# A change to a kernel

A Trainium2 kernel in raw Bass. Each change is traced through the code before it is run; then its result is given, and at the end why.

## The inputs

From the reference program:

~~~python
kernel_name = 'mk_recurrent_d1_jaxref_r8_65c235'
~~~

The reference program's inputs, by name, type and shape:

~~~text
L0_attn_X: float32 [8, 256, 256]
L0_attn_ln_w: float32 [256]
L0_attn_ln_b: float32 [256]
L0_attn_W_in: float32 [256, 768]
L0_attn_b_in: float32 [768]
L0_attn_W_out: float32 [256, 256]
L0_attn_b_out: float32 [256]
L0_ffn_gate_weight: float32 [8, 256]
L0_ffn_gate_up_proj: float32 [8, 1024, 256]
L0_ffn_down_proj: float32 [8, 256, 512]
~~~

## The kernel

This version passes the check below. Parts that the changes do not touch are left out, as marked.

~~~python
from contextlib import ExitStack
import concourse.bass as bass
from concourse import mybir
P = 128
F32 = mybir.dt.float32
F32R = mybir.dt.float32r
I32 = mybir.dt.int32
ALU = mybir.AluOpType
ACT = mybir.ActivationFunctionType
AX_X = mybir.AxisListType.X
B, S, D = 8, 256, 256
NT = B * S // P
TPB = S // P
KD = D // P
E, TOPK = 8, 2
I = 512
KI = I // P
HALF = D // 2
QTR = HALF // 2
JOBS = (TOPK * NT * P + E * (P - 1)) // P
EPS = 1e-5
WARM = 45
XCH = 4
GRP = 2
RW = 3
NA = 4
CREDIT = 16
C_IDENT = 0
C_UPPER = C_IDENT + P
C_COS = C_UPPER + P
C_SIN = C_COS + TPB * QTR
C_REV = C_SIN + TPB * QTR
C_CONT = C_REV + E * NT
C_GRID = C_CONT + E * NT
C_JOB = C_GRID + E * NT
C_ROW = C_JOB + JOBS * E
C_ALL = C_ROW + 3
class Chain:
    def __init__(self, eng, sem):
        self.eng, self.sem, self.start, self.n, self.i, self.per = eng, sem, 0, 0, None, 0
    def enter(self, i, per):
        self.start, self.n, self.i, self.per = self.start + self.n, 0, i, per
    def leave(self, trips):
        assert self.n == self.per, self.n
        self.start, self.n, self.i = self.start + self.per * trips, 0, None
    def link(self, ins):
        ins.then_inc(self.sem, 1)
        self.n += 1
        at = self.start + self.n
        self.eng.wait_ge(self.sem, at if self.i is None else self.i * self.per + at)
def moe_mix_kernel(nc, x, ln_w, ln_b, w_in, b_in, w_out, b_out, w_gate, w_gu, w_dn, consts, out):
    with ExitStack() as ctx:
        def sb(name, shape, dt=F32):
            return ctx.enter_context(nc.sbuf_tensor(name, shape, dt))
        def sem(name):
            return ctx.enter_context(nc.semaphore(name))
        rows_in = nc.dram_tensor("rows_in", [JOBS * P, D], F32, kind="Internal").ap()
        rows_out = nc.dram_tensor("rows_out", [JOBS * P, D], F32, kind="Internal").ap()
        st_gu = sb("st_gu", [P, KD, 2 * I])
        gu_h, gu_l = (sb(n, [P, RW, KD, 2 * I], F32R) for n in ("gu_h", "gu_l"))
        dn_h, dn_l = (sb(n, [P, RW, KI, D], F32R) for n in ("dn_h", "dn_l"))
        win_h, win_l = (sb(n, [P, KD, 3 * D], F32R) for n in ("win_h", "win_l"))
        wout_h, wout_l = (sb(n, [P, KD, D], F32R) for n in ("wout_h", "wout_l"))
        wgate = sb("wgate", [P, KD, E])
        bias = sb("bias", [2, 4 * D], F32R)
        ones2 = sb("ones2", [2, P], F32R)
        lnwb = sb("lnwb", [P, 2, KD])
        lnb2 = sb("lnb2", [P, KD, 2])
        cst = sb("cst", [P, C_ALL])
        ones = sb("ones", [P, P])
        ident = cst[:, C_IDENT:C_IDENT + P]
        upper = cst[:, C_UPPER:C_UPPER + P]
        xs = sb("xs", [P, NT, D])
        xn = sb("xn", [P, NT, D])
        ss = xs
        bns = sb("bns", [P, NT, 6])
        mv = sb("mv", [P, 2, NT, 2])
        eps = sb("eps", [P, 1])
        std = sb("std", [P, 2, NT])
        rstd = sb("rstd", [P, 2, NT])
        ET = E * NT
        xnT = sb("xnT", [P, 2, KD, P])
        pr = sb("pr", [P, ET])
        ex = sb("ex", [P, ET])
        tmp = sb("tmp", [P, ET])
        first = sb("first", [P, ET])
        second = sb("second", [P, ET])
        both = sb("both", [P, ET])
        cum = sb("cum", [P, ET])
        before = sb("before", [P, ET])
        slot = sb("slot", [P, ET])
        rt = sb("rt", [P, 8, NT])
        wts = sb("wts", [P, 2, NT])
        slots_f = sb("slots_f", [P, 2, NT])
        slots_i = sb("slots_i", [P, 2, NT], I32)
        nblk = sb("nblk", [P, E])
        blk_end = sb("blk_end", [P, E])
        blk_beg = sb("blk_beg", [P, E])
        blk_end_i = sb("blk_end_i", [1, E], I32)
# ... lines 100 to 102 left out
        def cutter(tensor, size):
            at = [0]
            def cut(*shape):
                n = 1
                for d in shape:
                    n *= d
                v = tensor[:, at[0]:at[0] + n]
                at[0] += n
                assert at[0] <= size
                names = "abcd"[:len(shape)]
                if len(shape) > 1:
                    v = v.rearrange(f"p ({' '.join(names)}) -> p {' '.join(names)}", **dict(zip(names, shape)))
                return v
            return cut
        work_a = sb("work_a", [P, 4608])
        cut = cutter(work_a, 4608)
        win = cut(KD, 3 * D)
        wout = cut(KD, D)
        brow = cut(4 * D)[0:2, :]
        winf = cut(KD, 3 * D)
        cut = cutter(work_a, 4608)
        h0 = cut(TPB, D)
        qk = cut(2, TPB, 2, D)
        rc = cut(TPB, 2, HALF)
        rs = cut(TPB, 2, HALF)
        kv = cut(TPB, D)
        ksq = cut(2, D)
        cut = cutter(sb("parts_a", [P, 3072], F32R), 3072)
        hT_h, hT_l = (cut(2, TPB, KD, P) for n in range(2))
        yT_h, yT_l = (cut(TPB, KD, P) for n in range(2))
        small = sb("small", [P, 12])
        knorm2, knorm, krec = (small[:, 2 * n:2 * n + 2] for n in range(3))
        amix = small[:, 6:6 + KD]
        work_j = sb("work_j", [P, 4096])
        cut = cutter(work_j, 4096)
        st_dn = cut(KI, D)
        xg = cut(2, D)
        sil = cut(2, I)
        bpart = sil[0:2, :, :].rearrange("p a b -> p (a b)")
        hid = cut(2, I)
        yo = cut(2, D)
        zeros = yo[:, 0, :]
        cut = cutter(sb("parts_j", [P, 3072], F32R), 3072)
        xT_h, xT_l = (cut(2, KD, P) for n in range(2))
        dT_h, dT_l = (cut(2, KI, P) for n in range(2))
        GRING, RING = 8, 4
        cut = cutter(work_j, 4096)
        y1 = cut(GRING, D)
        y2 = cut(GRING, D)
        fo = st_gu[:, 0, :].rearrange("p (u d) -> p u d", u=RING)
        xo = st_gu[:, 1, :].rearrange("p (u d) -> p u d", u=RING)
        bank = [ctx.enter_context(nc.psum_tensor(f"bank{n}", [P, 512], F32)) for n in range(8)]
        s_x = [sem(f"s_x{n}") for n in range(XCH)]; s_cst = sem("s_cst"); s_win = sem("s_win"); s_lnb = sem("s_lnb")
        s_wh = sem("s_wh"); s_wl = sem("s_wl"); s_brow = sem("s_brow"); s_bias = sem("s_bias"); s_wg = sem("s_wg")
        s_stgu = sem("s_stgu"); s_stdn = sem("s_stdn"); s_ready = sem("s_ready"); s_pool = sem("s_pool"); s_zero = sem("s_zero"); s_zfill = sem("s_zfill"); s_scat = sem("s_scat")
        s_xg = [sem(f"s_xg{n}") for n in range(2)]
        s_yst = [sem(f"s_yst{n}") for n in range(2)]
        s_gath = [sem(f"s_gath{n}") for n in range(GRING)]
        s_xo = [sem(f"s_xo{n}") for n in range(RING)]
        s_ost = [sem(f"s_ost{n}") for n in range(RING)]
        s_dve = sem("s_dve"); s_act = sem("s_act")
        s_ones = sem("s_ones"); s_mv = sem("s_mv"); s_std = sem("s_std"); s_ident = sem("s_ident"); s_win_f = sem("s_win_f")
        s_xn = sem("s_xn"); s_bsum = sem("s_bsum"); s_bhi = sem("s_bhi"); s_xTp = sem("s_xTp"); s_xT = sem("s_xT"); s_logit = sem("s_logit")
        s_shift = sem("s_shift"); s_exp = sem("s_exp"); s_pick = sem("s_pick"); s_pos = sem("s_pos")
        s_slots = sem("s_slots"); s_jobs = sem("s_jobs")
        s_h0 = sem("s_h0"); s_hTp = sem("s_hTp"); s_hTh = sem("s_hTh"); s_hTl = sem("s_hTl"); s_qkv = sem("s_qkv")
        s_rot = sem("s_rot"); s_right = sem("s_right"); s_rope = sem("s_rope"); s_kn = sem("s_kn")
        s_kv = sem("s_kv"); s_mix = sem("s_mix"); s_amix = sem("s_amix"); s_qTp = sem("s_qTp")
        s_yTh = sem("s_yTh"); s_yTl = sem("s_yTl"); s_att = sem("s_att"); s_sum = sem("s_sum")
        s_jT = sem("s_jT"); s_jxh = sem("s_jxh"); s_jx = sem("s_jx"); s_gate = sem("s_gate"); s_up = sem("s_up")
        s_sil = sem("s_sil"); s_hid = sem("s_hid"); s_hTq = sem("s_hTq"); s_dTh = sem("s_dTh"); s_dT = sem("s_dT")
        s_down = sem("s_down"); s_yo = sem("s_yo")
        s_f = sem("s_f"); s_g = sem("s_g"); s_o = sem("s_o")
        def wait(eng, s, n):
            eng.wait_ge(s, n + CREDIT)
        def start_at_credit(eng, *sems):
            for s in sems:
                eng.sem_inc(s, CREDIT)
        def bc(ap, n, e=E):
            return ap.rearrange("p (a t) -> p a t", a=1).broadcast_to([P, e, n])
        COMBINED = {b: range((b - NA) * NT // (B - NA), (b - NA + 1) * NT // (B - NA)) for b in range(NA, B)}
        block = ctx.enter_context(nc.Block())
        @block.sync
        def _(sp):
            start_at_credit(sp, *s_xg, *s_yst, *s_xo, *s_ost)
            xch = x.rearrange("(t p) d -> p t d", p=P)
            def load_piece(n):
                tiles = slice(n * NT // XCH, (n + 1) * NT // XCH)
                sp.dma_start(xs[:, tiles, :], xch[:, tiles, :]).then_inc(s_x[n], 16)
            sp.dma_start(ident, consts[:, C_IDENT:C_IDENT + P]).then_inc(s_ident, 16)
            for n in range(XCH):
                load_piece(n)
            sp.dma_start(wgate[:, :, :], w_gate).then_inc(s_wg, 16)
            sp.dma_start(lnwb[:, 0, :], ln_w).then_inc(s_win, 16)
            sp.dma_start(lnwb[:, 1, :], ln_b).then_inc(s_win, 16)
            sp.dma_start(win[:, :, :], w_in).then_inc(s_win, 16)
            sp.dma_start(wout[:, :, :], w_out).then_inc(s_win, 16)
            sp.dma_start(brow[:, 0:3 * D], b_in.broadcast_to([2, 3 * D])).then_inc(s_win, 16)
            sp.dma_start(brow[:, 3 * D:4 * D], b_out.broadcast_to([2, D])).then_inc(s_win, 16)
            sp.dma_start(cst[:, C_UPPER:C_ALL], consts[:, C_UPPER:C_ALL]).then_inc(s_cst, 16)
            sp.wait_ge(s_zero, 1)
            sp.dma_start(rows_in.rearrange("(j p) d -> p j d", p=P),
                         zeros.rearrange("p (a d) -> p a d", a=1).broadcast_to([P, JOBS, D])
                         ).then_inc(s_zfill, 16)
            def load(j, u):
                wait(sp, s_jT, j - 1)
                sp.dma_start(xg[:, u, :], rows_in[bass.ds(j * P, P), :]).then_inc(s_xg[u], 16)
            def store(j, u):
                wait(sp, s_yo, j + 1)
                sp.dma_start(rows_out[bass.ds(j * P, P), :], yo[:, u, :]).then_inc(s_yst[u], 16)
# ... lines 213 to 222 left out
            def load_x(t, u, round_):
                wait(sp, s_ost[u], 16 * round_)
                sp.dma_start(xo[:, u, :], x[bass.ds(t * P, P), :]).then_inc(s_xo[u], 16)
            def store_out(t, u):
                wait(sp, s_o, t + 1)
                sp.dma_start(out[bass.ds(t * P, P), :], xo[:, u, :]).then_inc(s_ost[u], 16)
# ... lines 229 to 241 left out
        def _(pool):
            chain = Chain(pool, s_pool)
            link = chain.link
            pool.memset(eps[:, :], EPS)
            pool.memset(zeros, 0.0).then_inc(s_zero, 1)
            pool.memset(ones2[:, :].bitcast(F32), 1.0)
            pool.memset(ones[:, :], 1.0).then_inc(s_ones, 1)
            pool.wait_ge(s_ones, 1)
            pool.wait_ge(s_x[XCH - 1], 16)
            pool.dma_start(st_gu[:, :, :], w_gu[:, 0, :, :]).then_inc(s_stgu, 16)
            pool.dma_start(st_dn, w_dn[:, 0, :, :]).then_inc(s_stdn, 16)
            pool.wait_ge(s_wh, 1)
            pool.tensor_tensor(win_l[:, :, :], winf, win_h[:, :, :].bitcast(F32), ALU.subtract)
            pool.tensor_tensor(wout_l[:, :, :], wout, wout_h[:, :, :].bitcast(F32), ALU.subtract).then_inc(s_wl, 1)
            def high(out_, in_):
                n = in_.shape[0]
                shape = list(in_.shape)
                one = ones[0:n, 0:1]
                if len(shape) == 3:
                    one = one.rearrange("p (a b) -> p a b", a=1)
                link(pool.tensor_tensor(out_, in_, one.broadcast_to(shape), ALU.mult))
            def split(e):
                w = e % RW
                if e >= RW:
                    pool.wait_ge(s_down, pool.value_load(blk_end_i[0:1, e - RW:e - RW + 1], min_val=0,
                                                         max_val=JOBS) + CREDIT)
                for staged, s_st, hi, lo, src in ((st_gu[:, :, :], s_stgu, gu_h, gu_l, w_gu),
                                                  (st_dn, s_stdn, dn_h, dn_l, w_dn)):
                    pool.wait_ge(s_st, 16 * (e + 1))
                    high(hi[:, w, :, :], staged)
                    ins = pool.tensor_tensor(lo[:, w, :, :], staged, hi[:, w, :, :].bitcast(F32), ALU.subtract)
                    link(ins)
                    if e + 1 < E:
                        pool.dma_start(staged, src[:, e + 1, :, :]).then_inc(s_st, 16)
                pool.sem_inc(s_ready, 1)
            split(0)
            pool.wait_ge(s_slots, 1)
            pool.wait_ge(s_zfill, 16)
            for t in range(NT):
                for c in range(TOPK):
                    pool.indirect_dma_start(
                        rows_in, bass.IndirectOffsetOnAxis(slots_i[:, c, t:t + 1], axis=0),
                        xn[:, t, :], None).then_inc(s_scat, 16)
            pool.wait_ge(s_jobs, 1)
            for e in range(1, E):
                split(e)
            for u in range(2):
                wait(pool, s_yst[u], 16 * ((JOBS + 1 - u) // 2))
            for t in range(NT):
                u = t % GRING
                if t >= GRING:
                    wait(pool, s_f, t - GRING + 1)
                for c, y in enumerate((y1, y2)):
                    pool.indirect_dma_start(
                        y[:, u, :], None,
                        rows_out, bass.IndirectOffsetOnAxis(slots_i[:, c, t:t + 1], axis=0)
                        ).then_inc(s_gath[u], 16)
        @block.scalar
        def _(act):
            start_at_credit(act, s_act, s_xT, s_hTh, s_right, s_kn, s_amix, s_yTh, s_sil, s_jxh, s_dTh, s_yo, s_g)
            def deviations(n, tiles):
                act.wait_ge(s_mv, GRP * n + tiles.start // (NT // GRP) + 1)
                act.activation(std[:, n, tiles], mv[:, n, tiles, 1], ACT.Sqrt, bias=eps[:, 0:1]).then_inc(s_std, 1)
            group = [slice(n * NT // GRP, (n + 1) * NT // GRP) for n in range(GRP)]
            act.wait_ge(s_ones, 1)
            deviations(0, group[0])
            for t in range(NT):
                wait(act, s_xTp, t + 1)
                if t >= 2:
                    wait(act, s_logit, t - 1)
                act.activation(xnT[:, t % 2, :, :], bank[t % 2][:, 0:D], ACT.Copy).then_inc(s_xT, 1)
                if t + 1 < NT and (t + 1) % (NT // GRP) == 0:
                    deviations(0, group[(t + 1) * GRP // NT])
                if t == NT // 2 + 1:
                    act.wait_ge(s_win, 16 * 6)
                    act.activation(lnb2[:, :, :],
                                   lnwb[:, 1, :].rearrange("p (k a) -> p k a", a=1).broadcast_to([P, KD, 2]),
                                   ACT.Copy).then_inc(s_lnb, 1)
            for k in range(KD):
                act.activation(winf[:, k, :], win[:, k, :], ACT.Copy, scale=lnwb[:, 0, k:k + 1])
                act.activation(win_h[:, k, :], win[:, k, :], ACT.Copy, scale=lnwb[:, 0, k:k + 1])
            act.activation(wout_h[:, :, :], wout[:, :, :], ACT.Copy).then_inc(s_wh, 1)
            deviations(1, group[0])
            act.wait_ge(s_bsum, 1)
            act.wait_ge(s_cst, 16)
            act.activation(bias[:, :], brow, ACT.Copy)
            act.activation(bpart, brow, ACT.Copy, scale=cst[0:2, C_ROW + 1:C_ROW + 2]).then_inc(s_bhi, 1)
            act.wait_ge(s_shift, 1)
            act.activation(ex[:, :], tmp[:, :], ACT.Exp).then_inc(s_exp, 1)
            def copy_turned(b, w):
                wait(act, s_hTp, b + 1)
                wait(act, s_qkv, TPB * (b - 1))
                act.activation(hT_h[:, w, :, :, :], bank[0][:, :], ACT.Copy).then_inc(s_hTh, 1)
            def copy_right(b, w, u):
                wait(act, s_qkv, TPB * b + u + 1)
                wait(act, s_qTp, b - 1)
                act.activation(qk[:, w, u, :, HALF:D],
                               bank[1 + u][:, :].rearrange("p (a d) -> p a d", a=2)[:, :, HALF:D],
                               ACT.Copy).then_inc(s_right, 1)
            def mix(b):
                wait(act, s_mix, b + 1)
                act.activation(amix[:, :], bank[4][:, 0:KD], ACT.Copy).then_inc(s_amix, 1)
                wait(act, s_amix, b + 1)
                wait(act, s_qTp, b + 1)
                wait(act, s_att, TPB * b)
                for u in range(TPB):
                    for k in range(KD):
                        ins = act.activation(yT_h[:, u, k, :], bank[5][:, u * D + k * P:u * D + (k + 1) * P],
                                             ACT.Copy, scale=amix[:, k:k + 1])
                ins.then_inc(s_yTh, 1)
            def norms(b, w):
                for u in range(TPB):
                    wait(act, s_rope, TPB * b + u + 1)
                    act.activation(ksq[:, u, :], qk[:, w, u, 1, :], ACT.Square,
                                   accum_out=knorm2[:, u:u + 1]).then_inc(s_act, 1)
                wait(act, s_act, TPB * (b + 1))
                wait(act, s_kv, b)
                act.activation(knorm[:, :], knorm2[:, :], ACT.Sqrt).then_inc(s_kn, 1)
            def step(b, w, ahead=2):
                if ahead >= 1:
                    copy_right(b + 1, 1 - w, 0)
                mix(b)
                if ahead >= 2:
                    copy_turned(b + 2, w)
                if ahead >= 1:
                    copy_right(b + 1, 1 - w, 1)
                    norms(b + 1, 1 - w)
            copy_turned(0, 0)
            copy_turned(1, 1)
            for u in range(TPB):
                copy_right(0, 0, u)
            norms(0, 0)
            deviations(1, group[1])
            with act.Fori(0, NA // 2) as i:
                for w in range(2):
                    step(2 * i + w, w)
            def silu(j, u):
                wait(act, s_gate, j + 1)
                wait(act, s_hid, j - 1)
                act.activation(sil[:, u, :], bank[u][:, :], ACT.Silu).then_inc(s_sil, 1)
            def turned(j, u):
                wait(act, s_jT, j + 1)
                wait(act, s_up, j - 1)
                act.activation(xT_h[:, u, :, :], bank[5][:, 0:D], ACT.Copy).then_inc(s_jxh, 1)
            def hidden(j, u):
                wait(act, s_hTq, j + 1)
                wait(act, s_down, j - 1)
                act.activation(dT_h[:, u, :, :], bank[4][:, :], ACT.Copy).then_inc(s_dTh, 1)
            def result(j, u, round_):
                wait(act, s_down, j + 1)
                wait(act, s_yst[u], 16 * round_)
                act.activation(yo[:, u, :], bank[6][:, 0:D], ACT.Copy).then_inc(s_yo, 1)
            act.wait_ge(s_zfill, 16)
            turned(0, 0)
# ... lines 396 to 417 left out
        def _(pe):
            start_at_credit(pe, s_xTp, s_logit, s_hTp, s_qkv, s_mix, s_qTp, s_att, s_jT, s_gate, s_up,
                            s_hTq, s_down)
            pe.wait_ge(s_ones, 1)
            for n in range(WARM):
                pe.matmul(bank[6][:, 0:P], ones[:, :], ones[:, :], start=True, stop=True)
            pe.wait_ge(s_ident, 16)
            pe.wait_ge(s_wg, 16)
            def turn_x(t, u):
                wait(pe, s_xn, t + 1)
                if t >= 2:
                    wait(pe, s_xT, t - 1)
                for k in range(KD):
                    ins = pe.transpose(bank[u][:, k * P:(k + 1) * P], xn[:, t, k * P:(k + 1) * P], ident)
                ins.then_inc(s_xTp, 1)
            def logits(t, u):
                wait(pe, s_xT, t + 1)
                lg = bank[7][:, 0:ET].rearrange("p (e t) -> p e t", e=E)
                for k in range(KD):
                    ins = pe.matmul(lg[:, :, t], xnT[:, u, k, :], wgate[:, k, :],
                                    start=(k == 0), stop=(k == KD - 1))
                ins.then_inc(s_logit, 1)
# ... lines 440 to 445 left out
            for o, lo, hi in ((bank[2], 0, 2 * D), (bank[3], 2 * D, 3 * D)):
                for k in range(KD):
                    ins = pe.matmul(o[0:2, 0:hi - lo], lnb2[:, k, :], win[:, k, lo:hi],
                                    start=(k == 0), stop=(k == KD - 1))
            ins.then_inc(s_brow, 1)
            def products(o, left, right):
                for k in range(KD):
                    (lh, ll), (rh, rl) = left(k), right(k)
                    for a, c in ((lh, rh), (lh, rl), (ll, rh)):
                        ins = pe.matmul(o, a, c, start=False, stop=(k == KD - 1 and a is ll))
                return ins
            def turn_h(b):
                wait(pe, s_h0, b + 1)
                wait(pe, s_hTl, b)
                for u in range(TPB):
                    for k in range(KD):
                        ins = pe.transpose(bank[0][:, u * D + k * P:u * D + (k + 1) * P],
                                           h0[:, u, k * P:(k + 1) * P], ident)
                ins.then_inc(s_hTp, 1)
            def project(b, w, u):
                t = TPB * b + u
                if u == 0:
                    wait(pe, s_hTl, b + 1)
                    wait(pe, s_rot, TPB * b)
                for o, lo, hi in ((bank[1 + u][:, :], 0, 2 * D), (bank[3 + 3 * u][:, 0:D], 2 * D, 3 * D)):
                    if u == 0 and lo:
                        wait(pe, s_kv, b)
                    pe.matmul(o, ones2[:, :], bias[:, lo:hi], start=True, stop=False)
                    ins = products(o, lambda k: (hT_h[:, w, u, k, :], hT_l[:, w, u, k, :]),
                                   lambda k: (win_h[:, k, lo:hi], win_l[:, k, lo:hi]))
                ins.then_inc(s_qkv, 1)
# ... lines 477 to 490 left out
            def project_out(b):
                wait(pe, s_yTl, b + 1)
                wait(pe, s_sum, TPB * b)
                for u in range(TPB):
                    o = bank[7][:, u * D:(u + 1) * D]
                    pe.matmul(o, ones2[:, :], bias[:, 3 * D:4 * D], start=True, stop=False)
                    products(o, lambda k: (yT_h[:, u, k, :], yT_l[:, u, k, :]),
                             lambda k: (wout_h[:, k, :], wout_l[:, k, :])).then_inc(s_att, 1)
            def step(b, w, ahead=2):
                if ahead >= 1:
                    project(b + 1, 1 - w, 0)
                mix(b, w)
                if ahead >= 2:
                    turn_h(b + 2)
                if ahead >= 1:
                    project(b + 1, 1 - w, 1)
                pe.wait_ge(s_slots, 1)
                project_out(b)
            turn_h(0)
            turn_h(1)
            pe.wait_ge(s_bias, 1)
            pe.wait_ge(s_wl, 1)
            project(0, 0, 0)
            pe.wait_ge(s_pick, 1)
            pe.wait_ge(s_cst, 16)
            pe.matmul(bank[7][:, 0:ET], upper, both[:, :], start=True, stop=False)
            pe.matmul(bank[7][:, 0:ET], ones[:, :], before[:, :], start=False, stop=True)
            pe.matmul(bank[7][:, ET:ET + E], ones[:, :],
                      cum[:, :].rearrange("p (e t) -> p e t", e=E)[:, :, NT - 1],
                      start=True, stop=True).then_inc(s_pos, 1)
            project(0, 0, 1)
            with pe.Fori(0, NA // 2) as i:
                for w in range(2):
                    step(2 * i + w, w)
            wait(pe, s_hTl, NA + 2)
            wait(pe, s_rot, TPB * (NA + 1))
            wait(pe, s_kv, NA + 1)
            wait(pe, s_yTl, NA)
            pe.wait_ge(s_jobs, 1)
            def expert(j):
                return pe.value_load(jobi[0:1, bass.ds(j, 1)], min_val=0, max_val=E - 1)
            def turn(j, u, round_):
                wait(pe, s_xg[u], 16 * (round_ + 1))
                wait(pe, s_jx, j)
                for k in range(KD):
                    ins = pe.transpose(bank[5][:, k * P:(k + 1) * P], xg[:, u, k * P:(k + 1) * P], ident)
                ins.then_inc(s_jT, 1)
# ... lines 538 to 551 left out
            def turn_hidden(j, u):
                wait(pe, s_hid, j + 1)
                wait(pe, s_dT, j)
                for c in range(KI):
                    ins = pe.transpose(bank[4][:, c * P:(c + 1) * P], hid[:, u, c * P:(c + 1) * P], ident)
                ins.then_inc(s_hTq, 1)
            def down(j, u, w):
                wait(pe, s_dTh, j + 1)
                wait(pe, s_yo, j)
                wait(pe, s_dT, j + 1)
                n = 0
                for c in range(KI):
                    hi, lo = (g[:, bass.ds(w, 1), c, :] for g in (dn_h, dn_l))
                    for a, b_ in ((dT_h, hi), (dT_l, hi), (dT_h, lo)):
                        ins = pe.matmul(bank[6][:, 0:D], a[:, u, c, :], b_, start=(n == 0), stop=(n == 3 * KI - 1))
                        n += 1
                ins.then_inc(s_down, 1)
            def ready(e):
                pe.wait_ge(s_ready, e + 1)
                return e % RW
            def job_step(j, u, this, nxt, turned=None):
                at = ready(nxt) if nxt is not None else None
                if nxt is not None:
                    half(j + 1, 1 - u, at, 0)
                turn_hidden(j, u)
                if turned is not None:
                    turn(j + 2, u, turned)
                if nxt is not None:
                    half(j + 1, 1 - u, at, 1)
                after = expert(j + 2) if turned is not None else None
                down(j, u, this % RW)
                return after
# ... lines 584 to 592 left out
            def from_carried():
                return [pe.snap(r, min_val=0, max_val=E - 1) for r in carried]
# ... lines 595 to 601 left out
            for j in range(JOBS - 3, JOBS):
                this, nxt = nxt, job_step(j, j % 2, this, nxt, turned=j // 2 + 1 if j + 2 < JOBS else None)
            wait(pe, s_yo, JOBS)
            for b in range(NA, B):
                step(b, b % 2, ahead=min(2, B - 1 - b))
        @block.vector
        def _(dve):
            chain = Chain(dve, s_dve)
            link = chain.link
            start_at_credit(dve, s_rope, s_xn, s_h0, s_hTl, s_rot, s_kv, s_yTl, s_sum, s_jx, s_hid, s_dT, s_f, s_o)
            def aggregate(n, tiles):
                for t in range(tiles.start, tiles.stop):
                    ins = dve.bn_aggr(mv[:, n, t, :], bns[:, t, :])
                ins.then_inc(s_mv, 1)
            def reciprocals(n, tiles):
                dve.wait_ge(s_std, GRP * n + tiles.start // (NT // GRP) + 1)
                link(dve.reciprocal(rstd[:, n, tiles], std[:, n, tiles]))
            def moments(n, tiles):
                for t in range(tiles.start, tiles.stop):
                    if n == 0 and t % (NT // XCH) == 0:
                        dve.wait_ge(s_x[t * XCH // NT], 16)
                    ins = dve.bn_stats(bns[:, t, :], (xs, xn)[n][:, t, :])
                link(ins)
                aggregate(n, tiles)
            group = [slice(n * NT // GRP, (n + 1) * NT // GRP) for n in range(GRP)]
            for tiles in group:
                moments(0, tiles)
                reciprocals(0, tiles)
                for t in range(tiles.start, tiles.stop):
                    dve.tensor_scalar(xn[:, t, :], xs[:, t, :], mv[:, 0, t, 0:1], rstd[:, 0, t:t + 1],
                                      ALU.subtract, ALU.mult).then_inc(s_xn, 1)
            wait(dve, s_xn, NT)
            moments(1, group[0])
            dve.wait_ge(s_brow, 1)
            dve.wait_ge(s_win, 16 * 6)
            dve.tensor_tensor(brow[:, 0:2 * D], brow[:, 0:2 * D], bank[2][0:2, :], ALU.add)
            dve.tensor_tensor(brow[:, 2 * D:3 * D], brow[:, 2 * D:3 * D], bank[3][0:2, 0:D], ALU.add).then_inc(s_bsum, 1)
            reciprocals(1, group[0])
            def normalise(b):
                wait(dve, s_hTp, b)
                for u in range(TPB):
                    t = TPB * b + u
                    ins = dve.tensor_scalar(h0[:, u:u + 1, :], xn[:, bass.ds(t, 1), :], mv[:, 1, bass.ds(t, 1), 0],
                                            rstd[:, 1, bass.ds(t, 1)], ALU.subtract, ALU.mult)
                ins.then_inc(s_h0, 1)
            def low_turned(b, w):
                wait(dve, s_hTh, b + 1)
                dve.tensor_tensor(hT_l[:, w, :, :, :], bank[0][:, :], hT_h[:, w, :, :, :].bitcast(F32),
                                  ALU.subtract).then_inc(s_hTl, 1)
            def rotate(b, w, u):
                t = TPB * b + u
                wait(dve, s_right, t + 1)
                ab = bank[1 + u][:, :].rearrange("p (a d) -> p a d", a=2)
                for o, c in ((rc, C_COS), (rs, C_SIN)):
                    tab = cst[:, c + u * QTR:c + (u + 1) * QTR].rearrange("p (a b f) -> p a b f", a=1, b=1)
                    ins = dve.tensor_tensor(
                        o[:, u, :, :].rearrange("p a (b f) -> p a b f", b=2),
                        ab[:, :, 0:HALF].rearrange("p a (b f) -> p a b f", b=2),
                        tab.broadcast_to([P, 2, 2, QTR]), ALU.mult)
                ins.then_inc(s_rot, 1)
                wait(dve, s_rot, t + 1)
                dve.tensor_tensor(qk[:, w, u, :, 0:QTR], rc[:, u, :, 0:QTR], rs[:, u, :, QTR:HALF], ALU.subtract)
                dve.tensor_tensor(qk[:, w, u, :, QTR:HALF], rc[:, u, :, QTR:HALF], rs[:, u, :, 0:QTR],
                                  ALU.add).then_inc(s_rope, 1)
            def weigh(b, w):
                wait(dve, s_rope, TPB * (b + 1))
                wait(dve, s_mix, b)
                for u in range(TPB):
                    dve.tensor_tensor(kv[:, u, :], bank[3 + 3 * u][:, 0:D], qk[:, w, u, 1, :], ALU.mult)
                wait(dve, s_kn, b + 1)
                dve.reciprocal(krec[:, :], knorm[:, :]).then_inc(s_kv, 1)
            def low_mixed(b):
                wait(dve, s_yTh, b + 1)
                for u in range(TPB):
                    for k in range(KD):
                        ins = dve.scalar_tensor_tensor(
                            yT_l[:, u, k, :], bank[5][:, u * D + k * P:u * D + (k + 1) * P], amix[:, k:k + 1],
                            yT_h[:, u, k, :].bitcast(F32), ALU.mult, ALU.subtract)
                ins.then_inc(s_yTl, 1)
            def add_input(b):
                wait(dve, s_att, TPB * (b + 1))
                for u in range(TPB):
                    t = TPB * b + u
                    dve.tensor_tensor(ss[:, bass.ds(t, 1), :], bank[7][:, u * D:(u + 1) * D],
                                      xn[:, bass.ds(t, 1), :], ALU.add).then_inc(s_sum, 1)
            def step(b, w, ahead=3):
                if ahead >= 1:
                    rotate(b + 1, 1 - w, 0)
                low_mixed(b)
                if ahead >= 2:
                    low_turned(b + 2, w)
                if ahead >= 3:
                    normalise(b + 3)
                if ahead >= 1:
                    rotate(b + 1, 1 - w, 1)
                    weigh(b + 1, 1 - w)
                add_input(b)
            et = lambda a: a.rearrange("p (e t) -> p e t", e=E)
            te = lambda a: a.rearrange("p (e t) -> p t e", e=E)
            logits = bank[7][:, 0:ET]
            top, total, rtotal, m1, m2, i1, den, rden = (rt[:, n, :] for n in range(8))
            wait(dve, s_logit, NT)
            link(dve.tensor_reduce(top, te(logits), AX_X, ALU.max))
            dve.tensor_tensor(et(tmp[:, :]), et(logits), bc(top, NT), ALU.subtract).then_inc(s_shift, 1)
            dve.wait_ge(s_wh, 1)
            normalise(0)
            dve.wait_ge(s_exp, 1)
            link(dve.tensor_reduce(total, te(ex[:, :]), AX_X, ALU.add))
            link(dve.reciprocal(rtotal, total))
            link(dve.tensor_tensor(et(pr[:, :]), et(ex[:, :]), bc(rtotal, NT), ALU.mult))
            dve.wait_ge(s_bhi, 1)
            dve.scalar_tensor_tensor(bias[:, :], bias[:, :].bitcast(F32), cst[0:2, C_ROW + 2:C_ROW + 3], bpart,
                                     ALU.mult, ALU.add).then_inc(s_bias, 1)
            normalise(1)
            rev = cst[:, C_REV:C_REV + ET]
            dve.wait_ge(s_cst, 16)
            for m, pick in ((m1, first), (m2, second)):
                link(dve.tensor_reduce(m, te(pr[:, :]), AX_X, ALU.max))
                link(dve.tensor_tensor(et(tmp[:, :]), et(pr[:, :]), bc(m, NT), ALU.is_equal))
                link(dve.tensor_tensor(tmp[:, :], tmp[:, :], rev, ALU.mult))
                link(dve.tensor_reduce(i1, te(tmp[:, :]), AX_X, ALU.max))
                link(dve.tensor_tensor(et(pick[:, :]), et(rev), bc(i1, NT), ALU.is_equal))
                if pick is first:
                    link(dve.scalar_tensor_tensor(pr[:, :], first[:, :], -2.0, pr[:, :], ALU.mult, ALU.add))
                    low_turned(0, 0)
                    normalise(2)
            link(dve.tensor_tensor(both[:, :], first[:, :], second[:, :], ALU.add))
            link(dve.tensor_tensor_scan(cum[:, :], cst[:, C_CONT:C_CONT + ET], both[:, :], 0.0, ALU.mult, ALU.add))
            dve.tensor_tensor(before[:, :], cum[:, :], both[:, :], ALU.subtract).then_inc(s_pick, 1)
            link(dve.tensor_tensor(den, m1, m2, ALU.add))
            link(dve.reciprocal(rden, den))
            for c, m in enumerate((m1, m2)):
                link(dve.tensor_tensor(wts[:, c, :], m, rden, ALU.mult))
            low_turned(1, 1)
            dve.wait_ge(s_pos, 1)
            count = bank[7][:, ET:ET + E]
            link(dve.tensor_tensor(et(tmp[:, :]), count.rearrange("p (e a) -> p e a", a=1).broadcast_to([P, E, NT]),
                                   et(cst[:, C_GRID:C_GRID + ET]), ALU.is_gt))
            link(dve.tensor_reduce(nblk[:, :], et(tmp[:, :]), AX_X, ALU.add))
            link(dve.tensor_tensor_scan(blk_end[:, :], ones[:, 0:E], nblk[:, :], 0.0, ALU.mult, ALU.add))
            link(dve.tensor_tensor(blk_beg[:, :], blk_end[:, :], nblk[:, :], ALU.subtract))
            link(dve.tensor_scalar(blk_beg[:, :], blk_beg[:, :], float(P), None, ALU.mult))
            link(dve.tensor_tensor(et(slot[:, :]), et(bank[7][:, 0:ET]),
                                   blk_beg[:, :].rearrange("p (e a) -> p e a", a=1).broadcast_to([P, E, NT]), ALU.add))
            for c, pick in enumerate((first, second)):
                link(dve.tensor_tensor(tmp[:, :], slot[:, :], pick[:, :], ALU.mult))
                link(dve.tensor_reduce(slots_f[:, c, :], te(tmp[:, :]), AX_X, ALU.add))
            dve.tensor_copy(slots_i[:, :, :], slots_f[:, :, :]).then_inc(s_slots, 1)
            dve.wait_ge(s_slots, 1)
            link(dve.tensor_copy(blk_end_i[:, :], blk_end[0:1, :]))
            jt = jobt[:, :].rearrange("p (j e) -> p j e", e=E)
            link(dve.tensor_tensor(jt, cst[0:1, C_JOB:C_JOB + JOBS * E].rearrange("p (j e) -> p j e", e=E),
                                   blk_end[0:1, :].rearrange("p (a e) -> p a e", a=1).broadcast_to([1, JOBS, E]),
                                   ALU.is_ge))
            link(dve.tensor_reduce(jobf[:, :], jt, AX_X, ALU.add))
            dve.tensor_scalar(jobi[:, :], jobf[:, :], float(E - 1), None, ALU.min).then_inc(s_jobs, 1)
            dve.wait_ge(s_wl, 1)
            for u in range(TPB):
                rotate(0, 0, u)
            weigh(0, 0)
            for tiles in group[1:]:
                moments(1, tiles)
                reciprocals(1, tiles)
            with dve.Fori(0, NA // 2) as i:
                for w in range(2):
                    step(2 * i + w, w)
            def turned(j, u):
                wait(dve, s_jxh, j + 1)
                wait(dve, s_up, j - 1)
                dve.tensor_tensor(xT_l[:, u, :, :], bank[5][:, 0:D], xT_h[:, u, :, :].bitcast(F32),
                                  ALU.subtract).then_inc(s_jx, 1)
            def product(j, u):
                wait(dve, s_up, j + 1)
                wait(dve, s_sil, j + 1)
                wait(dve, s_hTq, j - 1)
                dve.tensor_tensor(hid[:, u, :], bank[2 + u][:, :], sil[:, u, :], ALU.mult).then_inc(s_hid, 1)
            def hidden(j, u):
                wait(dve, s_dTh, j + 1)
                wait(dve, s_down, j - 1)
                dve.tensor_tensor(dT_l[:, u, :, :], bank[4][:, :], dT_h[:, u, :, :].bitcast(F32),
                                  ALU.subtract).then_inc(s_dT, 1)
            turned(0, 0)
            turned(1, 1)
# ... lines 785 to 796 left out
            for b in range(NA, B):
                step(b, b % 2, ahead=B - 1 - b)
                for t in COMBINED[b]:
# ... lines 800 to 804 left out
                    dve.scalar_tensor_tensor(fo[:, u, :], y2[:, g, :], wts[:, 1, t:t + 1], fo[:, u, :],
                                             ALU.mult, ALU.add).then_inc(s_f, 1)
                for t in COMBINED[b]:
                    u = t % RING
                    wait(dve, s_g, t + 1)
                    link(dve.tensor_tensor(fo[:, u, :], ss[:, t, :], fo[:, u, :], ALU.mult))
                    wait(dve, s_xo[u], 16 * (t // RING + 1))
                    dve.tensor_tensor(xo[:, u, :], xo[:, u, :], fo[:, u, :], ALU.add).then_inc(s_o, 1)
def _constants():
    import numpy as np
# ... lines 815 to 822 left out
    c[:, C_CONT:C_CONT + E * NT] = np.tile((np.arange(NT) > 0), E)
    c[:, C_GRID:C_GRID + E * NT] = np.tile(P * np.arange(NT), E)
# ... lines 825 to 828 left out
def kernel(**inputs):
# ... lines 830 to 834 left out
    def chunks(w):
        return w.reshape(-1, P, w.shape[-1]).transpose(1, 0, 2)
# ... lines 837 to 852 left out
    for name, v in host.items():
        v = np.ascontiguousarray(v)
        arrays[f"in_{name}"] = v
        args.append(nc.dram_tensor(f"in_{name}", v.shape, mybir.dt.from_np(v.dtype), kind="ExternalInput").ap())
    args.append(nc.dram_tensor("result", (B * S, D), F32, kind="ExternalOutput").ap())
# ... lines 858 to 861 left out
~~~

## The check

Each version is built for the chip and then run in the instruction-level simulator with its race detector on. The run must end, and the outputs must be finite and agree with the reference within bounds. A version can fail by a data race, a semaphore race, a deadlock, NaN or inf, wrong values, a read of memory that it has not written, or a refusal by the build. The simulator fills memory that was never written with NaN and refuses most reads of bytes that still belong to an earlier tile.

## Change 1, to the kernel above

~~~diff
--- before.py
+++ after.py
@@ -19,7 +19,7 @@
 QTR = HALF // 2
 JOBS = (TOPK * NT * P + E * (P - 1)) // P
 EPS = 1e-5
-WARM = 45
+WARM = 34
 XCH = 4
 GRP = 2
 RW = 3
@@ -75,7 +75,10 @@
         ss = xs
         bns = sb("bns", [P, NT, 6])
         mv = sb("mv", [P, 2, NT, 2])
+        sums = sb("sums", [P, 2, NT // 2])
+        dif = sb("dif", [P, NT // 2])
         eps = sb("eps", [P, 1])
+        unused = sb("unused", [P, 1])
         std = sb("std", [P, 2, NT])
         rstd = sb("rstd", [P, 2, NT])
         ET = E * NT
@@ -161,7 +164,7 @@
         s_xo = [sem(f"s_xo{n}") for n in range(RING)]
         s_ost = [sem(f"s_ost{n}") for n in range(RING)]
         s_dve = sem("s_dve"); s_act = sem("s_act")
-        s_ones = sem("s_ones"); s_mv = sem("s_mv"); s_std = sem("s_std"); s_ident = sem("s_ident"); s_win_f = sem("s_win_f")
+        s_ones = sem("s_ones"); s_mv = sem("s_mv"); s_std = sem("s_std"); s_ident = sem("s_ident"); s_sums = sem("s_sums")
         s_xn = sem("s_xn"); s_bsum = sem("s_bsum"); s_bhi = sem("s_bhi"); s_xTp = sem("s_xTp"); s_xT = sem("s_xT"); s_logit = sem("s_logit")
         s_shift = sem("s_shift"); s_exp = sem("s_exp"); s_pick = sem("s_pick"); s_pos = sem("s_pos")
         s_slots = sem("s_slots"); s_jobs = sem("s_jobs")
@@ -250,9 +253,6 @@
             pool.wait_ge(s_x[XCH - 1], 16)
             pool.dma_start(st_gu[:, :, :], w_gu[:, 0, :, :]).then_inc(s_stgu, 16)
             pool.dma_start(st_dn, w_dn[:, 0, :, :]).then_inc(s_stdn, 16)
-            pool.wait_ge(s_wh, 1)
-            pool.tensor_tensor(win_l[:, :, :], winf, win_h[:, :, :].bitcast(F32), ALU.subtract)
-            pool.tensor_tensor(wout_l[:, :, :], wout, wout_h[:, :, :].bitcast(F32), ALU.subtract).then_inc(s_wl, 1)
             def high(out_, in_):
                 n = in_.shape[0]
                 shape = list(in_.shape)
@@ -275,6 +275,9 @@
                         pool.dma_start(staged, src[:, e + 1, :, :]).then_inc(s_st, 16)
                 pool.sem_inc(s_ready, 1)
             split(0)
+            pool.wait_ge(s_wh, 1)
+            pool.tensor_tensor(win_l[:, :, :], winf, win_h[:, :, :].bitcast(F32), ALU.subtract)
+            pool.tensor_tensor(wout_l[:, :, :], wout, wout_h[:, :, :].bitcast(F32), ALU.subtract).then_inc(s_wl, 1)
             pool.wait_ge(s_slots, 1)
             pool.wait_ge(s_zfill, 16)
             for t in range(NT):
@@ -304,30 +307,31 @@
                 act.activation(std[:, n, tiles], mv[:, n, tiles, 1], ACT.Sqrt, bias=eps[:, 0:1]).then_inc(s_std, 1)
             group = [slice(n * NT // GRP, (n + 1) * NT // GRP) for n in range(GRP)]
             act.wait_ge(s_ones, 1)
+            act.activation(unused[:, :], ones[:, 0:1], ACT.Sqrt)
             deviations(0, group[0])
             for t in range(NT):
                 wait(act, s_xTp, t + 1)
                 if t >= 2:
                     wait(act, s_logit, t - 1)
                 act.activation(xnT[:, t % 2, :, :], bank[t % 2][:, 0:D], ACT.Copy).then_inc(s_xT, 1)
-                if t + 1 < NT and (t + 1) % (NT // GRP) == 0:
-                    deviations(0, group[(t + 1) * GRP // NT])
+                if t == NT // GRP - 3:
+                    deviations(0, group[1])
                 if t == NT // 2 + 1:
                     act.wait_ge(s_win, 16 * 6)
                     act.activation(lnb2[:, :, :],
                                    lnwb[:, 1, :].rearrange("p (k a) -> p k a", a=1).broadcast_to([P, KD, 2]),
                                    ACT.Copy).then_inc(s_lnb, 1)
+            deviations(1, group[0])
+            act.wait_ge(s_shift, 1)
+            act.activation(ex[:, :], tmp[:, :], ACT.Exp).then_inc(s_exp, 1)
             for k in range(KD):
                 act.activation(winf[:, k, :], win[:, k, :], ACT.Copy, scale=lnwb[:, 0, k:k + 1])
                 act.activation(win_h[:, k, :], win[:, k, :], ACT.Copy, scale=lnwb[:, 0, k:k + 1])
             act.activation(wout_h[:, :, :], wout[:, :, :], ACT.Copy).then_inc(s_wh, 1)
-            deviations(1, group[0])
             act.wait_ge(s_bsum, 1)
             act.wait_ge(s_cst, 16)
             act.activation(bias[:, :], brow, ACT.Copy)
             act.activation(bpart, brow, ACT.Copy, scale=cst[0:2, C_ROW + 1:C_ROW + 2]).then_inc(s_bhi, 1)
-            act.wait_ge(s_shift, 1)
-            act.activation(ex[:, :], tmp[:, :], ACT.Exp).then_inc(s_exp, 1)
             def copy_turned(b, w):
                 wait(act, s_hTp, b + 1)
                 wait(act, s_qkv, TPB * (b - 1))
@@ -366,8 +370,19 @@
                 if ahead >= 1:
                     copy_right(b + 1, 1 - w, 1)
                     norms(b + 1, 1 - w)
+            def sum_up(tiles):
+                for t in range(tiles.start, tiles.stop):
+                    for n, f in enumerate((ACT.Copy, ACT.Square)):
+                        if t > group[1].start:
+                            act.wait_ge(s_sums, 2 * (t - group[1].start) + n - 1)
+                        act.activation(xnT[:, n, :, :], xn[:, t, :], f,
+                                       accum_out=sums[:, n, t - group[1].start:t + 1 - group[1].start]
+                                       ).then_inc(s_sums, 1)
+            middle = (group[1].start + NT) // 2
             copy_turned(0, 0)
+            sum_up(slice(group[1].start, middle))
             copy_turned(1, 1)
+            sum_up(slice(middle, NT))
             for u in range(TPB):
                 copy_right(0, 0, u)
             norms(0, 0)
@@ -508,9 +523,6 @@
                 project_out(b)
             turn_h(0)
             turn_h(1)
-            pe.wait_ge(s_bias, 1)
-            pe.wait_ge(s_wl, 1)
-            project(0, 0, 0)
             pe.wait_ge(s_pick, 1)
             pe.wait_ge(s_cst, 16)
             pe.matmul(bank[7][:, 0:ET], upper, both[:, :], start=True, stop=False)
@@ -518,7 +530,10 @@
             pe.matmul(bank[7][:, ET:ET + E], ones[:, :],
                       cum[:, :].rearrange("p (e t) -> p e t", e=E)[:, :, NT - 1],
                       start=True, stop=True).then_inc(s_pos, 1)
-            project(0, 0, 1)
+            pe.wait_ge(s_bias, 1)
+            pe.wait_ge(s_wl, 1)
+            for u in range(TPB):
+                project(0, 0, u)
             with pe.Fori(0, NA // 2) as i:
                 for w in range(2):
                     step(2 * i + w, w)
@@ -632,10 +647,6 @@
                                       ALU.subtract, ALU.mult).then_inc(s_xn, 1)
             wait(dve, s_xn, NT)
             moments(1, group[0])
-            dve.wait_ge(s_brow, 1)
-            dve.wait_ge(s_win, 16 * 6)
-            dve.tensor_tensor(brow[:, 0:2 * D], brow[:, 0:2 * D], bank[2][0:2, :], ALU.add)
-            dve.tensor_tensor(brow[:, 2 * D:3 * D], brow[:, 2 * D:3 * D], bank[3][0:2, 0:D], ALU.add).then_inc(s_bsum, 1)
             reciprocals(1, group[0])
             def normalise(b):
                 wait(dve, s_hTp, b)
@@ -709,9 +720,6 @@
             link(dve.tensor_reduce(total, te(ex[:, :]), AX_X, ALU.add))
             link(dve.reciprocal(rtotal, total))
             link(dve.tensor_tensor(et(pr[:, :]), et(ex[:, :]), bc(rtotal, NT), ALU.mult))
-            dve.wait_ge(s_bhi, 1)
-            dve.scalar_tensor_tensor(bias[:, :], bias[:, :].bitcast(F32), cst[0:2, C_ROW + 2:C_ROW + 3], bpart,
-                                     ALU.mult, ALU.add).then_inc(s_bias, 1)
             normalise(1)
             rev = cst[:, C_REV:C_REV + ET]
             dve.wait_ge(s_cst, 16)
@@ -722,12 +730,19 @@
                 link(dve.tensor_reduce(i1, te(tmp[:, :]), AX_X, ALU.max))
                 link(dve.tensor_tensor(et(pick[:, :]), et(rev), bc(i1, NT), ALU.is_equal))
                 if pick is first:
+                    dve.wait_ge(s_brow, 1)
+                    dve.wait_ge(s_win, 16 * 6)
+                    dve.tensor_tensor(brow[:, 0:2 * D], brow[:, 0:2 * D], bank[2][0:2, :], ALU.add)
+                    dve.tensor_tensor(brow[:, 2 * D:3 * D], brow[:, 2 * D:3 * D], bank[3][0:2, 0:D], ALU.add).then_inc(s_bsum, 1)
                     link(dve.scalar_tensor_tensor(pr[:, :], first[:, :], -2.0, pr[:, :], ALU.mult, ALU.add))
                     low_turned(0, 0)
                     normalise(2)
             link(dve.tensor_tensor(both[:, :], first[:, :], second[:, :], ALU.add))
             link(dve.tensor_tensor_scan(cum[:, :], cst[:, C_CONT:C_CONT + ET], both[:, :], 0.0, ALU.mult, ALU.add))
             dve.tensor_tensor(before[:, :], cum[:, :], both[:, :], ALU.subtract).then_inc(s_pick, 1)
+            dve.wait_ge(s_bhi, 1)
+            dve.scalar_tensor_tensor(bias[:, :], bias[:, :].bitcast(F32), cst[0:2, C_ROW + 2:C_ROW + 3], bpart,
+                                     ALU.mult, ALU.add).then_inc(s_bias, 1)
             link(dve.tensor_tensor(den, m1, m2, ALU.add))
             link(dve.reciprocal(rden, den))
             for c, m in enumerate((m1, m2)):
@@ -755,13 +770,18 @@
                                    ALU.is_ge))
             link(dve.tensor_reduce(jobf[:, :], jt, AX_X, ALU.add))
             dve.tensor_scalar(jobi[:, :], jobf[:, :], float(E - 1), None, ALU.min).then_inc(s_jobs, 1)
+            assert GRP == 2
+            tiles = group[1]
+            dve.wait_ge(s_sums, NT)
+            link(dve.tensor_scalar(mv[:, 1, tiles, 0], sums[:, 0, :], 1.0 / D, None, ALU.mult))
+            link(dve.tensor_tensor(dif[:, :], mv[:, 1, tiles, 0], mv[:, 1, tiles, 0], ALU.mult))
+            dve.scalar_tensor_tensor(mv[:, 1, tiles, 1], sums[:, 1, :], 1.0 / D, dif[:, :], ALU.mult, ALU.subtract
+                                     ).then_inc(s_mv, 1)
             dve.wait_ge(s_wl, 1)
             for u in range(TPB):
                 rotate(0, 0, u)
             weigh(0, 0)
-            for tiles in group[1:]:
-                moments(1, tiles)
-                reciprocals(1, tiles)
+            reciprocals(1, tiles)
             with dve.Fori(0, NA // 2) as i:
                 for w in range(2):
                     step(2 * i + w, w)
~~~

### Trace

1. Hunks in order.
- `WARM` 45 to 34: fewer warm-up matmuls into bank 6.
- New SBUF: `sums` [P,2,8], `dif` [P,8], `unused` [P,1].
- `s_win_f` is renamed to `s_sums`.
- Pool: the `win_l`/`wout_l` subtractions and their `s_wh` wait move behind `split(0)`.
- ACT: an extra Sqrt into `unused`. `deviations(0, group[1])` moves from t=7 to t=5. `deviations(1, group[0])` and the Exp move ahead of the `winf`/`win_h`/`wout_h` block.
- ACT: `sum_up` writes `xnT` and `sums`, and increments `s_sums`.
- PE: `project(0,0,0)` and its waits on `s_bias` and `s_wl` move behind the `s_pos` matmuls.
- DVE: the `s_brow` and `s_win` waits with the two `brow` additions move from before `normalise(0)` into the `pick is first` branch.
- DVE: the `bias` combination moves behind `s_pick`.
- DVE: `moments(1, group[1])` gives way to three operations on `sums`. `reciprocals(1, tiles)` stays after `weigh(0, 0)`.

2. `WARM` and the new tensors. Bank 6 is next written by `project(0,0,1)`, on the same PE queue. The new tensors take 64+32+4 bytes per partition. `unused` is written once and read by nobody. Its input `ones` is covered by `act.wait_ge(s_ones, 1)`.

3. Pool move. `split(0)` waits only on `s_stgu` and `s_stdn`, whose DMAs Pool issued just before. Is `winf` overwritten before Pool reads it later? In `work_a`, the first cut gives win 0:1536, wout 1536:2048, brow 2048:3072, winf 3072:4608. The second gives h0 0:512, qk 512:2560, rc 2560:3072, rs 3072:3584, kv 3584:4096, ksq 4096:4608. `rs`, `kv` and `ksq` are written in or after `rotate(0,0,0)`, which follows DVE's `dve.wait_ge(s_wl, 1)`; `ksq` comes through `s_rope`. `qk` over `wout` is written by `copy_right`, after `s_qkv`, hence after PE's `s_wl` wait. Those aliases close.

4. `deviations(0, group[1])` at t=5 waits for `s_mv` >= 0+1+1 = 2. DVE reaches that after `s_std` >= 1 and the eight `xn` tiles 0..7, with no wait on ACT's t=5 or later work. DVE then waits for `s_std` >= 2, which this call supplies. There is no cycle.

5. ACT order. `deviations(1, group[0])` waits for `s_mv` >= 3, which DVE makes after `s_xn` reaches 16. DVE's `reciprocals(1, group[0])` waits for `s_std` >= 3 and gets it. DVE then waits for `s_logit` 16 and increments `s_shift`. ACT runs Exp, then the weight copies, then `s_wh`. DVE waits for `s_wh`, runs `normalise(0)`, then waits for `s_exp`. This runs through.

6. The removed DVE block took `dve.wait_ge(s_brow, 1)` with it. What did that wait protect besides `brow`? `s_brow` marks the end of the PE matmuls `pe.matmul(o[0:2, 0:hi - lo], lnb2[:, k, :], win[:, k, lo:hi], ...)`. With k=0, lo=0, hi=512 the moving operand is `work_a[:, 0:512]`. By step 3 those are exactly the bytes of `h0` (TPB*D = 512 columns). `normalise(0)` writes `h0[:, u:u + 1, :]` for u=0,1, thus columns 0:256 and 256:512.

7. Does another wait before `normalise(0)` order that read?
- `wait(dve, s_logit, NT)`: `s_brow`'s loop stands at the top level of the PE body, and no later printed PE line calls `logits`. The sixteen logit groups therefore precede it, and 16 in `s_logit` says nothing of the matmuls behind them.
- `dve.wait_ge(s_wh, 1)`: ACT increments it after `s_xTp` 16, `s_logit` up to 14, `s_win`, `s_mv` 3 and `s_shift`. None follows `s_brow`. It covers ACT's own reads of `win` only.
- `wait(dve, s_hTp, b)` with b=0 asks for the credit alone.
- `s_x`, `s_std` and `s_xn` do not depend on these matmuls.
So PE's read of `win[:, 0, 0:512]` and DVE's write of `h0` are unordered. The first `s_brow` wait now comes after `normalise(0)` and `normalise(1)`. The Trainium skill's architecture overview says that engines run in parallel and synchronise only through semaphores, so a likely lead in time is no order.

8. Lines 440 to 445 are left out. They lie on PE ahead of the matmuls. A wait there can delay PE but cannot make DVE wait for matmuls printed after it.

9. `normalise(1)` waits for `s_hTp` 1, made by `turn_h(0)`, issued behind the `s_brow` matmuls. MATMULs complete in order according to the Trainium skill's TensorE page, so only the first `h0` write is exposed.

10. `bsum` and `bias` cycle test. `s_bsum` comes before `low_turned(0, 0)`, which needs `s_hTh` 1 from ACT's `copy_turned(0, 0)`, which sits behind ACT's `s_bsum` wait. The increment comes first, so this closes. ACT then increments `s_bhi`, and DVE waits for it after `s_pick`. PE waits for `s_pick`, then `s_bias`. Banks 2 and 3 are read by DVE before `s_bsum`, and `project` overwrites them after `s_bias`. This closes.

11. `sum_up`. For t=8 there is no wait; the previous readers of `xnT` are logits 14 and 15, ordered through `s_logit` 16 and `s_shift`. At t=9, n=0 it waits for 1, and n=1 for 2. At t=15, n=1 it waits for 14. Each wait covers the write two back, to the same half of `xnT`. The total is 16, matching `dve.wait_ge(s_sums, NT)`. `copy_turned(1,1)` between the halves needs `s_hTp` 2, from `s_h0` 2 and `s_hTl` 1, both reachable.

12. Moments. Mean is sum/256 and variance is sum of squares/256 minus mean squared; `xn` is already normalised, so cancellation is small. The two links order `mv` and `dif`. `s_mv` reaches 4, and `deviations(1, group[1])` waits for 2+1+1 = 4. Tile 8 is first used in `normalise(4)`, inside the loop, after `reciprocals(1, tiles)`.

13. Weighing. The remaining places close. The alias of `h0` over `win` lost its only order against the PE bias-row matmuls, on every schedule as far as ordering goes. The values probably come out right because PE usually finishes earlier, but a race detector should report the pair. The forecast is a data race on `work_a[:, 0:512]`.

Verdict before the run: it fails with a data race (chance of passing: 6 in 100).

### Result

The version failed with a data race.

~~~text
RaceCondition: Single-core race (core 0)
WRITE(work_a) without proper synchronization with prior op READ(work_a) which is PE instruction #99, but this WRITE is only synchronized with PE instructions through #98.
Prior Instruction I-1253 :  PE Matmult wait:S[s_lnb]>=1 out=[dt.float32@bank2_set:[[512, 2], [1, 512]]] in=[dt.float32@work_a_set:[[4608, 128], [1, 512]], dt.float32@lnb2_set:[[4, 128], [1, 2]]] start_tensor_calc=True stop_tensor_calc=False tile_size=(128, 32) tile_position=(0, 0) 
Current Instruction I-2443 : DVE TensorScalarPtr wait:S[s_hTp]>=16 out=[dt.float32@work_a_set:[[4608, 128], [1, 256]]] in=[dt.float32@xn_set:[[4096, 128], [1, 256]], dt.float32@mv_set+32:[[64, 128], [2, 1]], dt.float32@rstd_set+16:[[32, 128], [1, 1]]] op0=AluOpType.subtract reverse0=False op1=AluOpType.mult reverse1=False apply_transpose=False is_tensor_scalar_addr=False is_scalar_tensor_tensor=False is_tensor_tensor_scan=False negate_second_output=False 
~~~

## Trying a fix

Step 7 already found this fault: PE instruction #99 (I-1253, behind `s_lnb`) reads `work_a` columns 0:512 as `win`, while I-2443, the first `h0` write of `normalise(0)`, knows PE only through #98. The moved `dve.wait_ge(s_brow, 1)` must precede that write.

~~~diff
--- before.py
+++ after.py
@@ -716,4 +716,5 @@
             dve.tensor_tensor(et(tmp[:, :]), et(logits), bc(top, NT), ALU.subtract).then_inc(s_shift, 1)
             dve.wait_ge(s_wh, 1)
+            dve.wait_ge(s_brow, 1)
             normalise(0)
             dve.wait_ge(s_exp, 1)
@@ -731,5 +732,4 @@
                 link(dve.tensor_tensor(et(pick[:, :]), et(rev), bc(i1, NT), ALU.is_equal))
                 if pick is first:
-                    dve.wait_ge(s_brow, 1)
                     dve.wait_ge(s_win, 16 * 6)
                     dve.tensor_tensor(brow[:, 0:2 * D], brow[:, 0:2 * D], bank[2][0:2, :], ALU.add)
~~~

`s_brow` is raised by the last bias-row matmul, so the earlier wait covers every PE read of `win` before `h0` is written; the later `brow` additions stay behind it on DVE. The matmuls need `s_lnb`, which ACT raises in its `xnT` loop, before it needs `s_shift`, so no cycle is seen. No count or space changes. What remains is a second race hidden by the first, or the new variance formula. Chance of passing: 88 in 100.

The patched version passed the check.

The run confirms that the earlier wait clears the reported race and brings no deadlock or wrong values in the simulator; the patched version was not run on a chip. The patch cures the fault: DVE now waits for the PE reads before it writes `h0`. It also holds `normalise(0)` behind the other three bias-row matmuls, which do not read the bytes of `h0`. The try's argument that there is no cycle rests in part on the left-out lines 440 to 445: the message shows the `s_lnb` wait, and for any other wait there only the pass in the simulator speaks. The `brow` additions stay where the change put them.

## Why change 1 failed

In the kernel before the change, `dve.wait_ge(s_brow, 1)` stood ahead of `normalise(0)` and so held back the writes of `h0` as well as the `brow` additions.

The rule comes from the message and from the Trainium skill's architecture overview: engines run in parallel and only semaphores order them. A chip is exposed too: a late PE would read normalised rows as weights. The DVE path through `s_wh` makes that unlikely, which is inferred from the code; it was not run on a chip.

The trace in hindsight. The forecast of a data race was right. Steps 6 and 7 decided it. In step 9, "the first `h0` write" has to mean both writes of `normalise(0)`: the matmul reads columns 0:512, so the write for u=1 is exposed like the one for u=0, and the message names only the first. Step 3 is wrong that `split(0)` waits only on `s_stgu` and `s_stdn`: `link` also makes Pool wait on `s_pool`, which Pool's own instructions raise, so the conclusion stands. Step 8 rests on left-out lines and bounds them rightly; the message shows only an `s_lnb` wait on the matmul, which holds PE and not DVE. The patched version keeps the moved Pool work, the offsets of `work_a`, the `s_wh` wait, `sum_up` and the new moments, so its pass shows no second fault from these in the simulator. The expectation in step 13 that the values come out right despite the race was not tested: the run stopped at the race.

To carry over. When a wait is moved later on an engine, list every read and write between its old and new place, and check each against the accesses that the wait covered: a pair on the same bytes with a write in it needs another order, aliases cut from one tensor included.
